# A change to a kernel

A Trainium2 kernel in Tile. Each change is traced through the code before it is run; then its result is given, and at the end why.

## The inputs

The reference program's inputs, by name, type and shape:

~~~text
x: float32 [2708, 128]
adj: float32 [2708, 2708]
L0_gnn_W: float32 [128, 128]
L0_gnn_b: float32 [128]
L1_gnn_W: float32 [128, 128]
L1_gnn_a: float32 [1, 256]
L2_gnn_weight: float32 [128, 128]
L2_gnn_bias: float32 [128]
L3_gnn_node_weight: float32 [256, 128]
L3_gnn_node_bias: float32 [128]
L3_gnn_edge_weight: float32 [128, 128]
L3_gnn_edge_bias: float32 [128]
~~~

## The kernel

This version passes the check below. Parts that the changes do not touch are left out, as marked.

~~~python
from contextlib import ExitStack
import concourse.bass as bass
import concourse.tile as tile
from concourse import mybir
# ... lines 5 to 10 stand in the diff
N = 2708
F = 128
P = 128
NT = (N + P - 1) // P
# ... lines 15 to 21 stand in the diff
LN_EPS = 1e-5
def rows(t):
    return min(P, N - t * P)
def width(b):
    return min(BW, N - b * BW)
def tiles(b):
    return range(b * (BW // P), min(NT, (b + 1) * (BW // P)))
@with_exitstack
def kernel_body(
    ctx: ExitStack,
    tc: tile.TileContext,
    xT: bass.AP,
    adjT: bass.AP,
    w0T: bass.AP,
    b0: bass.AP,
    w1: bass.AP,
    w1T: bass.AP,
    a1: bass.AP,
    w2T: bass.AP,
    b2: bass.AP,
    w3n: bass.AP,
    b3n: bass.AP,
    w3e: bass.AP,
    b3e: bass.AP,
    outT: bass.AP,
):
    nc = tc.nc
    const = ctx.enter_context(tc.tile_pool(name="const", bufs=1))
    res_pool = ctx.enter_context(tc.tile_pool(name="res", bufs=1))
    big = ctx.enter_context(tc.tile_pool(name="big", bufs=1))
    blk = ctx.enter_context(tc.tile_pool(name="blk", bufs=2))
    col = ctx.enter_context(tc.tile_pool(name="col", bufs=1))
    psum = ctx.enter_context(tc.tile_pool(name="psum", bufs=1, space=bass.MemoryType.PSUM))
    ident = const.tile([P, P], F32, tag="ident", name="ident")
    make_identity(nc, ident)
    ones = const.tile([P, P], F32, tag="ones", name="ones")
    nc.gpsimd.memset(ones, 1.0)
    mean_w = const.tile([P, P], F32, tag="mean_w", name="mean_w")
# ... lines 60 to 65 stand in the diff
        t = const.tile(shape, F32, tag=name, name=name)
        nc.scalar.dma_start(out=t, in_=src)
        return t
    w0T_s = load_const(w0T, [P, F], "w0T_s")
    nc.scalar.dma_start(out=x[:, :N], in_=xT)
    b0_s = load_const(b0, [P, 1], "b0_s")
    w1ext = const.tile([P, F + 2], F32, tag="w1ext", name="w1ext")
    nc.scalar.dma_start(out=w1ext[:, :F], in_=w1)
    w1T_s = load_const(w1T, [P, F], "w1T_s")
    a1_s = load_const(a1, [P, 2], "a1_s")
    w2T_s = load_const(w2T, [P, F], "w2T_s")
    b2_s = load_const(b2.partition_broadcast(P), [P, F], "b2_s")
    w3_s = const.tile([P, 3 * F], F32, tag="w3_s", name="w3_s")
    nc.scalar.dma_start(out=w3_s[:, :F], in_=w3n[:F, :])
    nc.scalar.dma_start(out=w3_s[:, F : 2 * F], in_=w3n[F:, :])
    nc.scalar.dma_start(out=w3_s[:, 2 * F :], in_=w3e)
    b3n_s = load_const(b3n.partition_broadcast(P), [P, F], "b3n_s")
    b3e_s = load_const(b3e.partition_broadcast(P), [P, F], "b3e_s")
    def acc_tile(b, name):
        return psum.tile([P, BW], F32, tag=f"acc{b}", name=name)
    def ps_tile(name):
        return psum.tile([P, BW], F32, tag="ps", name=name, bufs=2)
    def big_tile(tag, name, node_major=True, bufs=1):
        shape = [P, NT, F] if node_major else [P, NP]
        return big.tile(shape, F32, tag=tag, name=name, bufs=bufs)
    def bslice(b):
        return slice(b * BW, b * BW + width(b))
    resident = {}
    def stream_pool():
        return tc.tile_pool(name="stream", bufs=3)
    def a_row(pool, k):
        if k in resident:
            return resident[k]
        if k < RES:
            t = res_pool.tile([P, N], F32, tag=f"res{k}", name=f"res{k}")
            resident[k] = t
        else:
            t = pool.tile([P, N], F32, tag="as", name=f"as{k}")
        nc.sync.dma_start(out=t[: rows(k), :], in_=adjT[k * P : k * P + rows(k), :])
        return t
    def column_sums(dst, sq, b, w_col):
        for t in tiles(b):
            o = t * P - b * BW
            nc.tensor.matmul(dst[:, t : t + 1], lhsT=sq[:, o : o + P], rhs=w_col, start=True, stop=True)
    def square_block(src, b, name):
        sq = blk.tile([P, BW], F32, tag="sq", name=name)
        w = width(b)
        if w % P:
            nc.gpsimd.memset(sq[:, w : len(tiles(b)) * P], 0.0)
        nc.scalar.activation(sq[:, :w], src, AF.Square)
        return sq
    def bcast_block(src, b, name):
        ps = ps_tile(name)
        for t in tiles(b):
            o = t * P - b * BW
            nc.tensor.transpose(ps[:, o : o + P], src[:, t : t + 1].to_broadcast([P, P]), ident)
        return ps
    def node_major_products(rhs, n, evict):
        per = BW // n
        for t0 in range(0, NT, per):
            m = min(per, NT - t0)
            ps = ps_tile(f"nm{t0}")
            for u in range(m):
                nc.tensor.matmul(
                    ps[:, u * n : (u + 1) * n],
# ... lines 131 to 135 left out
            evict(t0, m, ps[:, : m * n].rearrange("p (u n) -> p u n", n=n))
    def layernorm(s, emit=None):
        st = acc_tile(0, "ln_st")
        for b in range(NB):
            w, cs = width(b), bslice(b)
            pm = ps_tile(f"mean{b}")
            nc.tensor.matmul(pm[:, :w], lhsT=mean_w, rhs=s[:, cs], start=True, stop=True)
            nc.vector.tensor_sub(s[:, cs], s[:, cs], pm[:, :w])
            sq = square_block(s[:, cs], b, f"lnsq{b}")
            column_sums(st, sq, b, mean_w[:, 0:1])
        rstd = col.tile([P, NT], F32, tag="rstd", name="rstd")
        nc.scalar.activation(rstd, st[:, :NT], AF.Sqrt, bias=eps_c)
        nc.vector.reciprocal(rstd, rstd)
        for b in range(NB):
            w, cs = width(b), bslice(b)
            pr = bcast_block(rstd, b, f"lnr{b}")
            nc.vector.tensor_mul(x[:, cs], s[:, cs], pr[:, :w])
            if emit is not None:
                emit(cs)
    def c_tile(name, n=NT):
        return col.tile([P, n], F32, tag=name, name=name)
    def clipped_norm(name, src, n=NT):
        t = c_tile(name, n)
        nc.vector.tensor_scalar(t, src, MIN_NORM2, None, op0=ALU.max)
        nc.scalar.activation(t, t, AF.Sqrt)
        return t
    def proj_scale(name, norm, n=NT):
        t = c_tile(name, n)
        nc.vector.tensor_scalar(t, norm, MAXNORM, None, op0=ALU.max)
        nc.vector.reciprocal(t, t)
        nc.vector.tensor_scalar(t, t, MAXNORM, None, op0=ALU.mult)
        return t
    def artanh(name, z0):
        z = c_tile(name + "z")
        nc.vector.tensor_scalar(z, z0, 1.0 - 1e-07, None, op0=ALU.min)
        lg = c_tile(name + "l")
        nc.vector.tensor_scalar(lg, z, -1.0, 1.0, op0=ALU.mult, op1=ALU.add)
        nc.vector.reciprocal(lg, lg)
        nc.vector.scalar_tensor_tensor(lg, z, 1.0, lg, op0=ALU.add, op1=ALU.mult)
        nc.scalar.activation(lg, lg, AF.Ln)
        w = c_tile(name + "w")
        nc.vector.tensor_mul(w, z, z)
        ser = c_tile(name + "s")
        nc.vector.tensor_scalar(ser, w, 1.0 / 19.0, None, op0=ALU.mult)
        for d in (17, 15, 13, 11, 9, 7, 5, 3):
            nc.vector.scalar_tensor_tensor(ser, ser, 1.0 / d, w, op0=ALU.add, op1=ALU.mult)
        nc.vector.scalar_tensor_tensor(ser, ser, 1.0, z, op0=ALU.add, op1=ALU.mult)
        nc.vector.scalar_tensor_tensor(ser, z, 0.3, ser, op0=ALU.is_lt, op1=ALU.mult)
        nc.vector.tensor_scalar(w, z, 0.3, 0.5, op0=ALU.is_ge, op1=ALU.mult)
        nc.vector.tensor_mul(lg, lg, w)
        nc.vector.tensor_add(ser, ser, lg)
        return ser
    def divided(name, a, b, n=NT):
        t = c_tile(name, n)
        nc.vector.reciprocal(t, b)
        nc.vector.tensor_mul(t, a, t)
        return t
    def multiplied(name, a, b, n=NT):
# ... lines 194 to 199 stand in the diff
            at = a_row(sp, k)
            kw = rows(k)
            for b in range(NB):
                nc.tensor.matmul(
                    deg[b][0:1, : width(b)],
                    lhsT=ones[:kw, 0:1],
                    rhs=at[:kw, bslice(b)],
# ... lines 207 to 212 stand in the diff
        for b in range(NB):
            nc.vector.tensor_copy(deg_row[0:1, bslice(b)], deg[b][0:1, : width(b)])
            for t in tiles(b):
                nc.tensor.matmul(
                    dps[:, t : t + 1],
                    lhsT=deg_row[0:1, t * P : (t + 1) * P],
                    rhs=ones[0:1, 0:1],
# ... lines 220 to 225 stand in the diff
        nc.vector.tensor_scalar(dbad, dcol, 0.0, None, op0=ALU.is_equal)
        nc.vector.tensor_add(dcol, dcol, dbad)
        nc.scalar.activation(dcol, dcol, AF.Sqrt)
        nc.vector.reciprocal(dcol, dcol)
        nc.vector.tensor_scalar(dbad, dbad, -1.0, 1.0, op0=ALU.mult, op1=ALU.add)
        nc.vector.tensor_mul(dcol, dcol, dbad)
        z = big_tile("z0", "z_l0")
        def evict_z(t0, m, ps):
            nc.vector.tensor_mul(
                z[:, t0 : t0 + m, :], ps, dcol[:, t0 : t0 + m].unsqueeze(2).to_broadcast([P, m, F])
            )
        node_major_products(w0T_s, F, evict_z)
        acc = [acc_tile(b, f"a0_{b}") for b in range(NB)]
        for k in range(NT):
            at = a_row(sp, k)
            kw = rows(k)
            for b in range(NB):
                nc.tensor.matmul(
                    acc[b][:, : width(b)],
                    lhsT=z[:kw, k, :],
                    rhs=at[:kw, bslice(b)],
                    start=(k == 0),
                    stop=False,
                    skip_group_check=True,
                )
        for b in range(NB):
            for t in tiles(b):
                o, kw = t * P - b * BW, rows(t)
                nc.tensor.matmul(
                    acc[b][:, o : o + kw],
                    lhsT=z[:kw, t, :],
                    rhs=ident[:kw, :kw],
                    start=False,
                    stop=(t == tiles(b)[-1]),
                    skip_group_check=True,
                )
        d_all = big_tile("z1", "d_all", node_major=False)
        s = big_tile("z2", "s0", node_major=False)
        for b in range(NB):
            w, cs = width(b), bslice(b)
            pd = bcast_block(dcol, b, f"db{b}")
            nc.scalar.copy(d_all[:, cs], pd[:, :w])
            nc.vector.tensor_mul(s[:, cs], acc[b][:, :w], d_all[:, cs])
            nc.vector.scalar_tensor_tensor(s[:, cs], s[:, cs], b0_s, x[:, cs], op0=ALU.add, op1=ALU.add)
        layernorm(s)
    pw = ps_tile("pw")
    nc.tensor.matmul(pw[:, :2], lhsT=w1T_s, rhs=a1_s, start=True, stop=True)
    nc.vector.tensor_copy(w1ext[:, F : F + 2], pw[:, :2])
    w_col = w1ext[:, F : F + 1]
    w_row = w1ext[:, F + 1 : F + 2]
    xw = big_tile("z0", "xw")
    rc = col.tile([P, NT, 2], F32, tag="rc", name="rc")
    def evict_xw(t0, m, ps):
# ... lines 279 to 369 stand in the diff
            at = a_row(sp, k)
            kw = rows(k)
            for b in range(NB):
                nc.tensor.matmul(
                    acc[b][:, : width(b)],
                    lhsT=u_sb[:kw, k, :],
                    rhs=at[:kw, bslice(b)],
# ... lines 377 to 383 stand in the diff
        layernorm(s)
        st = acc_tile(0, "xn_st")
        for b in range(NB):
            sq = square_block(x[:, bslice(b)], b, f"xsq{b}")
            column_sums(st, sq, b, ones[:, 0:1])
        xn = clipped_norm("xn", st[:, :NT])
        mx = big_tile("z0", "mx")
        tmp = big_tile("z2", "l2_tmp")
        def evict_mx(t0, m, ps):
            nc.vector.tensor_copy(mx[:, t0 : t0 + m, :], ps)
            nc.scalar.activation(tmp[:, t0 : t0 + m, :], ps, AF.Square)
        node_major_products(w2T_s, F, evict_mx)
        y = const.tile([P, F], F32, tag="y", name="y")
        ysq = const.tile([P, F], F32, tag="ysq", name="ysq")
        y2 = c_tile("y2", 1)
        nc.vector.tensor_mul(ysq, b2_s, b2_s)
        nc.vector.tensor_reduce(y2, ysq, AX.X, ALU.add)
        bn = clipped_norm("bn", y2, 1)
        bt = c_tile("bt", 1)
        nc.scalar.activation(bt, bn, AF.Tanh)
        bs = multiplied("bs", divided("bq", bt, bn, 1), proj_scale("bp", bt, 1), 1)
        nc.vector.tensor_scalar(y, b2_s, bs, None, op0=ALU.mult)
        nc.vector.tensor_mul(ysq, y, y)
        nc.vector.tensor_reduce(y2, ysq, AX.X, ALU.add)
        mx2 = c_tile("mx2")
        nc.vector.tensor_reduce(mx2, tmp, AX.X, ALU.add)
        mxy = c_tile("mxy")
        nc.vector.tensor_mul(tmp, mx, y.unsqueeze(1).to_broadcast([P, NT, F]))
        nc.vector.tensor_reduce(mxy, tmp, AX.X, ALU.add)
        mxn = clipped_norm("mxn", mx2)
        arg = multiplied("arg", divided("ratio", mxn, xn), artanh("at", xn))
        th = c_tile("th")
        nc.scalar.activation(th, arg, AF.Tanh)
        pj = proj_scale("pj", th)
        alpha = multiplied("alpha", divided("tq", th, mxn), pj)
        rn = multiplied("rn", th, pj)
        x2 = multiplied("x2", rn, rn)
        xy1 = multiplied("xy1", mxy, alpha)
        nc.vector.tensor_scalar(xy1, xy1, 2.0, 1.0, op0=ALU.mult, op1=ALU.add)
        dn = c_tile("dn")
        nc.vector.scalar_tensor_tensor(dn, x2, y2, xy1, op0=ALU.mult, op1=ALU.add)
        nc.vector.tensor_scalar(dn, dn, MIN_NORM, None, op0=ALU.max)
        nc.vector.reciprocal(dn, dn)
        ca = c_tile("ca")
        nc.vector.scalar_tensor_tensor(ca, xy1, y2, alpha, op0=ALU.add, op1=ALU.mult)
        nc.vector.tensor_mul(ca, ca, dn)
        cb = c_tile("cb")
        nc.vector.tensor_scalar(cb, x2, -1.0, 1.0, op0=ALU.mult, op1=ALU.add)
        nc.vector.tensor_mul(cb, cb, dn)
        h = big_tile("z1", "h")
        for t in range(NT):
            nc.scalar.activation(h[:, t, :], mx[:, t, :], AF.Copy, scale=ca[:, t : t + 1])
            nc.vector.scalar_tensor_tensor(
                h[:, t, :], y, cb[:, t : t + 1], h[:, t, :], op0=ALU.mult, op1=ALU.add
            )
        h2 = c_tile("h2")
        nc.scalar.activation(tmp, h, AF.Square)
        nc.vector.tensor_reduce(h2, tmp, AX.X, ALU.add)
# ... lines 442 to 445 left out
        fac = multiplied("fac", divided("lq", artanh("at", pn), pn), hp)
        nc.vector.tensor_mul(h, h, fac.unsqueeze(2).to_broadcast([P, NT, F]))
        acc = [acc_tile(b, f"a2_{b}") for b in range(NB)]
        for k in range(NT):
            at = a_row(sp, k)
            kw = rows(k)
            for b in range(NB):
                nc.tensor.matmul(
                    acc[b][:, : width(b)],
                    lhsT=h[:kw, k, :],
                    rhs=at[:kw, bslice(b)],
                    start=(k == 0),
                    stop=(k == NT - 1),
                )
        s = big_tile("z2", "s2", node_major=False)
        su = ps_tile("su")
        for b in range(NB):
            w, cs = width(b), bslice(b)
            sq = square_block(acc[b][:, :w], b, f"usq{b}")
            column_sums(su, sq, b, ones[:, 0:1])
            nc.vector.tensor_scalar(s[:, cs], acc[b][:, :w], 0.0, None, op0=ALU.max)
            sq = square_block(s[:, cs], b, f"rsq{b}")
            column_sums(su[:, NT : 2 * NT], sq, b, ones[:, 0:1])
        un = clipped_norm("un", su[:, :NT])
        vr = clipped_norm("vr", su[:, NT : 2 * NT])
        ut_ = c_tile("utanh")
# ... lines 472 to 476 left out
        nc.vector.tensor_mul(c1, c1, divided("ul", artanh("at", upn), upn))
        vn = multiplied("vn", c1, vr)
        nc.vector.tensor_scalar(vn, vn, MIN_NORM, None, op0=ALU.max)
        vt = c_tile("vt")
# ... lines 481 to 483 left out
        for b in range(NB):
            w, cs = width(b), bslice(b)
            pg = bcast_block(g, b, f"pg{b}")
            nc.vector.tensor_mul(s[:, cs], s[:, cs], pg[:, :w])
            nc.vector.tensor_add(s[:, cs], s[:, cs], x[:, cs])
        layernorm(s)
        prods = [big_tile(tag, f"prod{n}") for n, tag in enumerate(("z0", "z1", "z2"))]
        def evict_p(t0, m, ps):
            for n, eng in enumerate((nc.vector.tensor_copy, nc.scalar.copy, nc.vector.tensor_copy)):
                eng(prods[n][:, t0 : t0 + m, :], ps[:, :, n * F : (n + 1) * F])
        node_major_products(w3_s, 3 * F, evict_p)
        bsum = const.tile([P, F], F32, tag="bsum", name="bsum")
        nc.vector.tensor_add(bsum, b3n_s, b3e_s)
        with tc.tile_pool(name="l3", bufs=2) as mp:
            acc = [acc_tile(b, f"a3_{b}") for b in range(NB)]
            for k in range(NT):
                at = a_row(sp, k)
                kw = rows(k)
                pos = mp.tile([P, N], F32, tag="pos", name=f"pos{k}")
                neg = mp.tile([P, N], F32, tag="neg", name=f"neg{k}")
                dg = mp.tile([P, P], F32, tag="dg", name=f"dg{k}")
                nc.vector.tensor_scalar(pos[:kw, :], at[:kw, :], 0.0, None, op0=ALU.is_gt)
                nc.vector.tensor_scalar(neg[:kw, :], at[:kw, :], 0.0, None, op0=ALU.is_lt)
                nc.vector.tensor_mul(dg[:kw, :kw], at[:kw, k * P : k * P + kw], ident[:kw, :kw])
                for n, m in ((2, at), (0, pos), (1, neg)):
                    for b in range(NB):
                        nc.tensor.matmul(
# ... lines 511 to 515 left out
                            skip_group_check=True,
# ... lines 517 to 519 left out
                nc.tensor.matmul(
# ... lines 521 to 525 left out
                    skip_group_check=True,
                )
            s = mp.tile([P, N], F32, tag="pos", name="s3")
            for b in range(NB):
                cs = bslice(b)
# ... lines 531 to 567 left out
~~~

## The check

Each version is built for the chip and then run in the instruction-level simulator with its race detector on. The run must end, and the outputs must be finite and agree with the reference within bounds. A version can fail by a data race, a semaphore race, a deadlock, NaN or inf, wrong values, a read of memory that it has not written, or a refusal by the build. The simulator fills memory that was never written with NaN and refuses most reads of bytes that still belong to an earlier tile. Tile gives a tile its slot at its first write; tiles of one tag take their slots in the order in which the code first writes them, while other ready work may be reordered; a deadlock over slots is found when the kernel is built.

## Change 1, to the kernel above

~~~diff
--- before.py
+++ after.py
@@ -5,6 +5,8 @@
 from concourse.masks import make_identity
 from concourse._compat import with_exitstack
 F32 = mybir.dt.float32
+BF16 = mybir.dt.bfloat16
+I32 = mybir.dt.int32
 AF = mybir.ActivationFunctionType
 ALU = mybir.AluOpType
 AX = mybir.AxisListType
@@ -15,7 +17,15 @@
 NP = NT * P
 BW = 512
 NB = (N + BW - 1) // BW
-RES = 6
+RES = 4
+HALF = N // 2
+SB = 18
+NF = (N + SB - 1) // SB
+NFE = NF + 1
+CAP = 126
+DSTEP = CAP // SB
+GM = 26
+BIG = 3.0e38
 MAXNORM = 1.0 - 0.004
 MIN_NORM = 1e-15
 MIN_NORM2 = 1e-30
@@ -60,6 +70,35 @@
     nc.gpsimd.memset(mean_w, 1.0 / F)
     eps_c = const.tile([P, 1], F32, tag="eps", name="eps_c")
     nc.gpsimd.memset(eps_c, LN_EPS)
+    ones_b = const.tile([P, P], BF16, tag="ones_b", name="ones_b")
+    nc.gpsimd.memset(ones_b, 1.0)
+    upper = const.tile([P, P], BF16, tag="upper", name="upper")
+    nc.gpsimd.memset(upper, 1.0)
+    nc.gpsimd.affine_select(
+        out=upper, in_=upper, compare_op=ALU.is_ge, fill=0.0, base=-1, pattern=[[1, P]], channel_multiplier=-1
+    )
+    iota_i = const.tile([P, P * 2], I32, tag="iota_i", name="iota_i")
+    def iota(name, n, base, step, channel):
+        nc.gpsimd.iota(iota_i[:, :n], pattern=[[step, n]], base=base, channel_multiplier=channel)
+        t = const.tile([P, n], F32, tag=name, name=name)
+        nc.gpsimd.tensor_copy(t, iota_i[:, :n])
+        return t
+    iota_f = iota("iota_f", NFE, 0, 1, 0)
+    iota_sb = iota("iota_sb", NFE, 0, SB, 0)
+    iota_0 = iota("iota_0", P, 0, 1, 0)
+    iota_1 = iota("iota_1", GM, 1, 1, 0)
+    node2 = iota("node2", NT, 0, 2 * P, 2)
+    node_z = iota("node_z", NT, -N, P, 1)
+    unit0 = iota("unit0", 2, 0, -1, 1)
+    nc.gpsimd.tensor_scalar(unit0, unit0, 0.0, None, op0=ALU.is_equal)
+    valid = const.tile([P, NT], F32, tag="valid", name="valid")
+    nc.gpsimd.tensor_scalar(valid, node_z, 0.0, None, op0=ALU.is_lt)
+    pad_big = const.tile([P, NT], F32, tag="pad_big", name="pad_big")
+    nc.gpsimd.tensor_scalar(pad_big, node_z, 0.0, None, op0=ALU.is_ge)
+    nc.gpsimd.tensor_scalar(pad_big, pad_big, 1.0e30, None, op0=ALU.mult)
+    neg_sum = const.tile([P, NT], F32, tag="neg_sum", name="neg_sum")
+    nc.gpsimd.memset(neg_sum, 0.0)
+    row_sum = const.tile([P, NT], F32, tag="row_sum", name="row_sum")
     x = const.tile([P, NP], F32, tag="x", name="x")
     nc.gpsimd.memset(x[:, N:], 0.0)
     def load_const(src, shape, name):
@@ -194,6 +233,91 @@
         t = c_tile(name, n)
         nc.vector.tensor_mul(t, a, b)
         return t
+    def dense_attention(u_sb, xw, rc, w_row, w_col):
+        with tc.tile_pool(name="l1", bufs=2) as lp, tc.tile_pool(name="slices", bufs=NT - RES) as slp:
+            steps = [(b, j) for b in range(NB) for j in range(NT)]
+            den, den_t, rb = {}, {}, {}
+            slices, uacc = {}, {}
+            def leaky_exp(t):
+                nc.vector.scalar_tensor_tensor(t, t, 0.01, t, op0=ALU.mult, op1=ALU.max)
+                nc.scalar.activation(t, t, AF.Exp)
+            def prepare(i):
+                b, j = steps[i]
+                w, jw = width(b), rows(j)
+                if j == 0:
+                    pr = ps_tile(f"rb{b}")
+                    nc.tensor.matmul(
+                        pr[:, :w], lhsT=w_row.to_broadcast([P, P]), rhs=x[:, bslice(b)], start=True, stop=True
+                    )
+                    rb[b] = lp.tile([P, BW], F32, tag="rb", name=f"rb{b}")
+                    nc.scalar.copy(rb[b][:, :w], pr[:, :w])
+                pc = ps_tile(f"pc{i}")
+                nc.tensor.matmul(
+                    pc[:, :jw], lhsT=w_col.to_broadcast([P, P]), rhs=x[:, j * P : j * P + jw], start=True, stop=True
+                )
+                d = lp.tile([P, NT, P], F32, tag="den", name=f"den{i}")
+                for k in range(NT):
+                    nc.scalar.activation(d[:, k, :jw], pc[:, :jw], AF.Identity, bias=rc[:, k, 1:2])
+                leaky_exp(d[:, :, :jw])
+                den[i] = d
+                dt = lp.tile([P, BW], F32, tag="den_t", name=f"den_t{i}")
+                nc.scalar.activation(dt[:jw, :w], rb[b][:jw, :w], AF.Identity, bias=rc[:jw, j, 0:1])
+                leaky_exp(dt[:jw, :w])
+                den_t[i] = dt
+            def numerator(i):
+                b, j = steps[i]
+                w, jw = width(b), rows(j)
+                d = den.pop(i)
+                num = acc_tile(i % 4, f"num{i}")
+                for k in range(NT):
+                    kw = rows(k)
+                    if k < RES:
+                        rhs = resident[k][:kw, bslice(b)]
+                    else:
+                        if j == 0:
+                            slices[k] = slp.tile([P, BW], F32, tag="sl", name=f"sl{b}_{k}")
+                            nc.sync.dma_start(
+                                out=slices[k][:kw, :w], in_=adjT[k * P : k * P + kw, bslice(b)]
+                            )
+                        rhs = slices[k][:kw, :w]
+                    nc.tensor.matmul(num[:jw, :w], lhsT=d[:kw, k, :jw], rhs=rhs, start=(k == 0), stop=(k == NT - 1))
+                dt = den_t.pop(i)
+                att = lp.tile([P, BW], F32, tag="att", name=f"att{i}")
+                inv = lp.tile([P, BW], F32, tag="inv", name=f"inv{i}")
+                nc.vector.tensor_scalar(inv[:jw, :w], num[:jw, :w], 0.0, None, op0=ALU.is_equal)
+                nc.vector.tensor_add(inv[:jw, :w], num[:jw, :w], inv[:jw, :w])
+                nc.vector.scalar_tensor_tensor(
+                    att[:jw, :w], num[:jw, :w], 0.0, dt[:jw, :w], op0=ALU.not_equal, op1=ALU.mult
+                )
+                nc.vector.reciprocal(inv[:jw, :w], inv[:jw, :w])
+                nc.vector.tensor_mul(att[:jw, :w], att[:jw, :w], inv[:jw, :w])
+                return att
+            def aggregate(i, att):
+                b, j = steps[i]
+                w, jw = width(b), rows(j)
+                if j == 0:
+                    uacc[b] = acc_tile(4 + b % 2, f"uacc{b}")
+                nc.tensor.matmul(
+                    uacc[b][:, :w], lhsT=xw[:jw, j, :], rhs=att[:jw, :w], start=(j == 0), stop=(j == NT - 1)
+                )
+                if j == NT - 1:
+                    ut = lp.tile([P, BW], F32, tag="ut", name=f"ut{b}", bufs=1)
+                    nc.vector.tensor_copy(ut[:, :w], uacc.pop(b)[:, :w])
+                    pu = ps_tile(f"pu{b}")
+                    for t in tiles(b):
+                        o, kw = t * P - b * BW, rows(t)
+                        nc.tensor.transpose(pu[:kw, o : o + P], ut[:, o : o + kw], ident)
+                        nc.vector.tensor_copy(u_sb[:kw, t, :], pu[:kw, o : o + P])
+            prepare(0)
+            pending = None
+            for i in range(len(steps)):
+                if i + 1 < len(steps):
+                    prepare(i + 1)
+                att = numerator(i)
+                if pending is not None:
+                    aggregate(*pending)
+                pending = (i, att)
+            aggregate(*pending)
     with stream_pool() as sp:
         deg = [acc_tile(b, f"deg{b}") for b in range(NB)]
         for k in range(NT):
@@ -207,6 +331,10 @@
                     start=(k == 0),
                     stop=(k == NT - 1),
                 )
+            below = blk.tile([P, N], BF16, tag="below", name=f"below{k}", bufs=1)
+            nc.scalar.activation(
+                below[:kw, :], at[:kw, :], AF.Relu, scale=-1.0, accum_out=neg_sum[:kw, k : k + 1]
+            )
         deg_row = big_tile("z1", "deg_row", node_major=False)
         nc.gpsimd.memset(deg_row[0:1, N:], 1.0)
         dps = ps_tile("dps")
@@ -220,6 +348,7 @@
                     start=True,
                     stop=True,
                 )
+        nc.vector.tensor_copy(row_sum, dps[:, :NT])
         dcol = c_tile("dcol")
         dbad = c_tile("dbad")
         nc.vector.tensor_scalar(dcol, dps[:, :NT], 1.0, None, op0=ALU.add)
@@ -279,91 +408,324 @@
         nc.vector.tensor_copy(xw[:, t0 : t0 + m, :], ps[:, :, :F])
         nc.scalar.copy(rc[:, t0 : t0 + m, :], ps[:, :, F : F + 2])
     node_major_products(w1ext, F + 2, evict_xw)
-    u_sb = big_tile("z1", "u_sb")
-    with tc.tile_pool(name="l1", bufs=2) as lp, tc.tile_pool(name="slices", bufs=NT - RES) as slp:
-        steps = [(b, j) for b in range(NB) for j in range(NT)]
-        den, den_t, rb = {}, {}, {}
-        slices, uacc = {}, {}
-        def leaky_exp(t):
-            nc.vector.scalar_tensor_tensor(t, t, 0.01, t, op0=ALU.mult, op1=ALU.max)
-            nc.scalar.activation(t, t, AF.Exp)
-        def prepare(i):
-            b, j = steps[i]
-            w, jw = width(b), rows(j)
-            if j == 0:
-                pr = ps_tile(f"rb{b}")
-                nc.tensor.matmul(
-                    pr[:, :w], lhsT=w_row.to_broadcast([P, P]), rhs=x[:, bslice(b)], start=True, stop=True
-                )
-                rb[b] = lp.tile([P, BW], F32, tag="rb", name=f"rb{b}")
-                nc.scalar.copy(rb[b][:, :w], pr[:, :w])
-            pc = ps_tile(f"pc{i}")
-            nc.tensor.matmul(
-                pc[:, :jw], lhsT=w_col.to_broadcast([P, P]), rhs=x[:, j * P : j * P + jw], start=True, stop=True
-            )
-            d = lp.tile([P, NT, P], F32, tag="den", name=f"den{i}")
+    xw_d = tc.dram_tile([NP, F], F32, name="xw_d")
+    nc.sync.dma_start(out=xw_d.rearrange("(t p) f -> p t f", p=P), in_=xw)
+    r_c = c_tile("r_c")
+    nc.vector.tensor_copy(r_c, rc[:, :, 1])
+    e1 = c_tile("e1")
+    e2 = c_tile("e2")
+    gj = c_tile("gj")
+    nc.scalar.activation(e1, r_c, AF.Exp)
+    nc.scalar.activation(e2, r_c, AF.Exp, scale=0.01)
+    nc.scalar.activation(gj, rc[:, :, 0], AF.Exp, scale=0.99)
+    negc = c_tile("negc")
+    nc.vector.tensor_scalar(negc, rc[:, :, 0], -1.0, None, op0=ALU.mult)
+    nc.vector.tensor_add(negc, negc, pad_big)
+    r_b = big_tile("z2", "r_b", node_major=False)
+    q_b = big_tile("z1", "q_b", node_major=False)
+    for b in range(NB):
+        w, cs = width(b), bslice(b)
+        pr = bcast_block(r_c, b, f"rb{b}")
+        nc.vector.tensor_copy(r_b[:, cs], pr[:, :w])
+        nc.scalar.activation(q_b[:, cs], pr[:, :w], AF.Exp, scale=0.99)
+    flag_i = col.tile([1, 1], I32, tag="flag_i", name="flag_i")
+    with tc.tile_pool(name="grp", bufs=1) as gp:
+        w_all = gp.tile([P, GM, P], F32, tag="w_all", name="w_all")
+        xw_g = gp.tile([P, GM, F], F32, tag="xw_g", name="xw_g")
+        suf0 = gp.tile([1, N], F32, tag="suf0", name="suf0")
+        ks = gp.tile([P, GM, 3], F32, tag="ks", name="ks")
+        js = gp.tile([P, GM, 3], F32, tag="js", name="js")
+        inval = gp.tile([P, GM], F32, tag="inval", name="inval")
+        row_i = gp.tile([P, 2, GM], I32, tag="row_i", name="row_i")
+        xw_i = gp.tile([P, GM], I32, tag="xw_i", name="xw_i")
+        with tc.tile_pool(name="sort", bufs=1) as st_p:
+            def srt(shape, name, dt=F32, bufs=1, tag=None):
+                return st_p.tile(shape, dt, tag=tag or name, name=name, bufs=bufs)
+            rank_ps = ps_tile("rank_ps")
+            for t in range(NT):
+                kw = rows(t)
+                o = t * P
+                cm = srt([P, NP], f"cm{t}", BF16, 2, "cm")
+                dg = srt([P, P], f"dgc{t}", BF16, 2, "dgc")
+                rk = r_c[:kw, t : t + 1]
+                nc.gpsimd.memset(cm[:kw, N:], 0.0)
+                if t:
+                    nc.vector.tensor_scalar(cm[:kw, :o], r_b[:kw, :o], rk, None, op0=ALU.is_gt)
+                if o + P < N:
+                    nc.vector.tensor_scalar(
+                        cm[:kw, o + P : N], r_b[:kw, o + P : N], rk, None, op0=ALU.is_ge
+                    )
+                nc.vector.scalar_tensor_tensor(
+                    dg[:kw, :kw], r_b[:kw, o : o + kw], rk, upper[:kw, :kw], op0=ALU.is_ge, op1=ALU.mult
+                )
+                nc.vector.scalar_tensor_tensor(
+                    cm[:kw, o : o + kw], r_b[:kw, o : o + kw], rk, dg[:kw, :kw], op0=ALU.is_gt, op1=ALU.max
+                )
+                for s in range(NT):
+                    nc.tensor.matmul(
+                        rank_ps[:, s : s + 1],
+                        lhsT=cm[:kw, s * P : (s + 1) * P],
+                        rhs=ones_b[:kw, 0:1],
+                        start=(t == 0 and s == 0),
+                        stop=(t == NT - 1),
+                        skip_group_check=True,
+                    )
+            rank = srt([P, NT], "rank")
+            nc.vector.tensor_add(rank, rank_ps[:, :NT], pad_big)
+            thr_ps = ps_tile("thr_ps")
+            for t in range(NT):
+                oh = srt([P, NF], f"ohr{t}", F32, 3, "ohr")
+                nc.vector.tensor_scalar(
+                    oh, iota_sb[:, :NF], rank[:, t : t + 1], r_c[:, t : t + 1], op0=ALU.is_equal, op1=ALU.mult
+                )
+                nc.tensor.matmul(thr_ps[:, :NF], lhsT=ones, rhs=oh, start=(t == 0), stop=(t == NT - 1))
+            thr = srt([P, NF], "thr")
+            nc.vector.tensor_copy(thr, thr_ps[:, :NF])
+            nc.vector.memset(thr[:, 0:1], -BIG)
+            cj = srt([P, NT, NF], "cj", BF16)
+            jc_ps = ps_tile("jc_ps")
+            for t in range(NT):
+                nc.vector.tensor_scalar(cj[:, t, :], thr, negc[:, t : t + 1], None, op0=ALU.is_gt)
+                nc.tensor.matmul(jc_ps[:, :NF], lhsT=ones_b, rhs=cj[:, t, :], start=(t == 0), stop=(t == NT - 1))
+            jc = srt([P, NFE + DSTEP], "jc")
+            nc.vector.memset(jc[:, NF:], float(N))
+            nc.vector.tensor_copy(jc[:, :NF], jc_ps[:, :NF])
+            fj = srt([P, NT], "fj")
+            nc.vector.tensor_reduce(fj, cj, AX.X, ALU.add)
+            nc.vector.tensor_scalar(fj, fj, -1.0, float(NF - 1), op0=ALU.mult, op1=ALU.add)
+            step = srt([P, DSTEP, NF], "step")
+            lim = srt([P, NF], "lim")
+            nc.vector.tensor_scalar(lim, jc[:, :NF], float(CAP), None, op0=ALU.add)
+            for d in range(DSTEP):
+                nc.vector.tensor_tensor(step[:, d, :], jc[:, d + 1 : d + 1 + NF], lim, op=ALU.is_le)
+            nxt = srt([P, NFE], "nxt")
+            nc.vector.tensor_reduce(nxt[:, :NF], step.rearrange("p d f -> p f d"), AX.X, ALU.add)
+            okb = srt([P, 1], "okb")
+            nc.vector.tensor_reduce(okb, nxt[:, :NF], AX.X, ALU.min)
+            nc.vector.memset(nxt[:, NF:], 0.0)
+            nc.vector.tensor_add(nxt, nxt, iota_f)
+            nc.vector.tensor_scalar(nxt, nxt, float(NF), None, op0=ALU.min)
+            v = srt([P, GM + 1], "v")
+            nc.vector.memset(v[:, 0:1], 0.0)
+            for g in range(GM):
+                junk = srt([P, NFE], f"jk{g}", F32, 2, "jk")
+                nc.vector.scalar_tensor_tensor(
+                    junk,
+                    iota_f,
+                    v[:, g : g + 1],
+                    nxt,
+                    op0=ALU.is_equal,
+                    op1=ALU.mult,
+                    accum_out=v[:, g + 1 : g + 2],
+                )
+            good = srt([P, NT], "good")
+            tmpg = srt([P, NT], "tmpg")
+            nc.vector.tensor_scalar(good, row_sum, 1e-10, None, op0=ALU.is_ge)
+            nc.vector.scalar_tensor_tensor(good, row_sum, 1e10, good, op0=ALU.is_le, op1=ALU.mult)
+            for i in range(2):
+                nc.vector.scalar_tensor_tensor(good, rc[:, :, i], 10.0, good, op0=ALU.is_le, op1=ALU.mult)
+                nc.vector.scalar_tensor_tensor(good, rc[:, :, i], -10.0, good, op0=ALU.is_ge, op1=ALU.mult)
+            nc.vector.tensor_scalar(tmpg, neg_sum, 0.0, None, op0=ALU.is_le)
+            nc.vector.tensor_mul(good, good, tmpg)
+            nc.vector.tensor_scalar(good, good, okb, None, op0=ALU.mult)
+            nc.vector.tensor_scalar(okb, v[:, GM : GM + 1], float(NF), None, op0=ALU.is_equal)
+            nc.vector.tensor_scalar(good, good, okb, 0.0, op0=ALU.mult, op1=ALU.is_gt)
+            nc.vector.tensor_mul(good, good, valid)
+            gs = srt([P, 1], "gs")
+            nc.vector.tensor_reduce(gs, good, AX.X, ALU.add)
+            gps = ps_tile("gps")
+            nc.tensor.matmul(gps[0:1, 0:1], lhsT=gs, rhs=ones[:, 0:1], start=True, stop=True)
+            nc.vector.tensor_scalar(flag_i, gps[0:1, 0:1], float(N), None, op0=ALU.not_equal)
+            grid = [P, NT, GM]
+            def over_t(x):
+                return x.unsqueeze(1).to_broadcast(grid)
+            def over_g(x):
+                return x.unsqueeze(2).to_broadcast(grid)
+            vs = srt([P, GM + 1], "vs")
+            dv = srt([P, GM], "dv")
+            nc.vector.tensor_scalar(vs, v, float(SB), None, op0=ALU.mult)
+            nc.vector.memset(dv[:, 0:1], 0.0)
+            nc.vector.tensor_sub(dv[:, 1:], vs[:, 1:GM], vs[:, : GM - 1])
+            gk = srt([P, NT], "gk")
+            qk = srt([P, NT], "qk")
+            c3 = srt(grid, "c3")
+            nc.vector.tensor_tensor(c3, over_t(vs[:, :GM]), over_g(rank), op=ALU.is_le)
+            nc.vector.tensor_reduce(gk, c3, AX.X, ALU.add)
+            nc.vector.tensor_mul(c3, c3, over_t(dv))
+            nc.vector.tensor_reduce(qk, c3, AX.X, ALU.add)
+            nc.vector.tensor_sub(qk, rank, qk)
+            nc.vector.tensor_scalar(qk, qk, 2.0, None, op0=ALU.add)
+            gjn = srt([P, NT], "gjn")
+            mj = srt([P, NT], "mj")
+            ohg = srt(grid, "ohg", BF16)
+            nc.vector.tensor_tensor(c3, over_t(v[:, :GM]), over_g(fj), op=ALU.is_le)
+            nc.vector.tensor_reduce(gjn, c3, AX.X, ALU.add)
+            nc.vector.tensor_mul(gjn, gjn, valid)
+            nc.vector.tensor_tensor(ohg, over_t(iota_1[:, :GM]), over_g(gjn), op=ALU.is_equal)
+            t_a = BW // GM
+            parts = [(0, t_a), (t_a, NT)]
+            pos = srt(grid, "pos")
+            run = srt([P, NT, GM], "run")
+            for n, (ta, tb) in enumerate(parts):
+                tot = acc_tile(2 * n, f"tot{n}")
+                low = acc_tile(2 * n + 1, f"low{n}")
+                nn = (tb - ta) * GM
+                rhs = ohg[:, ta:tb, :].rearrange("p t g -> p (t g)")
+                nc.tensor.matmul(tot[:, :nn], lhsT=ones_b, rhs=rhs, start=True, stop=True)
+                nc.tensor.matmul(low[:, :nn], lhsT=upper, rhs=rhs, start=True, stop=True)
+                for t in range(ta, tb):
+                    o = (t - ta) * GM
+                    if t == 0:
+                        nc.vector.memset(run[:, 0, :], 0.0)
+                    if t + 1 < NT:
+                        nc.vector.tensor_add(run[:, t + 1, :], run[:, t, :], tot[:, o : o + GM])
+                nc.vector.tensor_add(
+                    pos[:, ta:tb, :], low[:, :nn].rearrange("p (t g) -> p t g", g=GM), run[:, ta:tb, :]
+                )
+            nc.vector.tensor_mul(pos, pos, ohg)
+            nc.vector.tensor_reduce(mj, pos, AX.X, ALU.add)
+            nc.vector.tensor_scalar(mj, mj, 2.0, None, op0=ALU.add)
+            vk = srt([P, NT, GM, 3], "vk")
+            vj = srt([P, NT, GM, 3], "vj")
+            nc.vector.tensor_tensor(c3, over_t(iota_1[:, :GM]), over_g(gk), op=ALU.is_equal)
+            for n, val in enumerate((node2, e1, e2)):
+                nc.vector.tensor_mul(vk[:, :, :, n], c3, over_g(val))
+            for n, val in enumerate((node_z, gj)):
+                nc.vector.tensor_mul(vj[:, :, :, n], ohg, over_g(val))
+            nc.vector.tensor_copy(vj[:, :, :, 2], ohg)
+            kps = ps_tile("kps")
+            jps = ps_tile("jps")
+            for dst, sl, val in ((kps, qk, vk), (jps, mj, vj)):
+                for t in range(NT):
+                    oh = srt([P, P], f"ohs{t}", F32, 3, "ohs")
+                    nc.vector.tensor_scalar(oh, iota_0, sl[:, t : t + 1], None, op0=ALU.is_equal)
+                    nc.tensor.matmul(
+                        dst[:, : 3 * GM],
+                        lhsT=oh,
+                        rhs=val[:, t, :, :].rearrange("p g n -> p (g n)"),
+                        start=(t == 0),
+                        stop=(t == NT - 1),
+                    )
+            nc.vector.tensor_copy(ks, kps[:, : 3 * GM].rearrange("p (g n) -> p g n", n=3))
+            nc.vector.tensor_copy(js, jps[:, : 3 * GM].rearrange("p (g n) -> p g n", n=3))
+            for h in range(2):
+                fi = srt([P, GM], f"fi{h}", F32, 2, "fi")
+                nc.vector.tensor_scalar(fi, ks[:, :, 0], float(h), 0.0, op0=ALU.add, op1=ALU.max)
+                nc.vector.tensor_scalar(row_i[:, h, :], fi, float(2 * N - 1), None, op0=ALU.min)
+            fj_i = srt([P, GM], "fj_i")
+            nc.vector.tensor_scalar(fj_i, js[:, :, 0], float(N), 0.0, op0=ALU.add, op1=ALU.max)
+            nc.vector.tensor_scalar(xw_i, fj_i, float(N), None, op0=ALU.min)
+            nc.vector.tensor_scalar(inval, js[:, :, 2], -1.0, 1.0, op0=ALU.mult, op1=ALU.add)
+            sc = srt([P, GM], "sc")
+            nc.vector.tensor_scalar(sc, ks[:, :, 1], -1.0, unit0[:, 0:1], op0=ALU.mult, op1=ALU.add)
+            bi = srt([P, GM], "bi")
+            nc.vector.tensor_scalar(bi, ks[:, :, 2], unit0[:, 1:2], None, op0=ALU.add)
+            nc.vector.tensor_copy(w_all[:, :, 0], sc)
+            nc.vector.tensor_copy(w_all[:, :, 1], bi)
+            for g in range(GM):
+                pg = ps_tile(f"gb{g}")
+                nc.tensor.transpose(pg[:, :P], js[:, g, 1:2].to_broadcast([P, P]), ident)
+                nc.scalar.activation(
+                    w_all[:, g, 2:], pg[:, 2:P], AF.Relu, scale=sc[:, g : g + 1], bias=bi[:, g : g + 1]
+                )
+                nc.gpsimd.indirect_dma_start(
+                    out=xw_g[:, g, :],
+                    out_offset=None,
+                    in_=xw_d,
+                    in_offset=bass.IndirectOffsetOnAxis(ap=xw_i[:, g : g + 1], axis=0),
+                )
+        with tc.tile_pool(name="stream1", bufs=3) as sp:
+            tot = [acc_tile(b, f"t1_{b}") for b in range(NB)]
             for k in range(NT):
-                nc.scalar.activation(d[:, k, :jw], pc[:, :jw], AF.Identity, bias=rc[:, k, 1:2])
-            leaky_exp(d[:, :, :jw])
-            den[i] = d
-            dt = lp.tile([P, BW], F32, tag="den_t", name=f"den_t{i}")
-            nc.scalar.activation(dt[:jw, :w], rb[b][:jw, :w], AF.Identity, bias=rc[:jw, j, 0:1])
-            leaky_exp(dt[:jw, :w])
-            den_t[i] = dt
-        def numerator(i):
-            b, j = steps[i]
-            w, jw = width(b), rows(j)
-            d = den.pop(i)
-            num = acc_tile(i % 4, f"num{i}")
-            for k in range(NT):
+                at = a_row(sp, k)
                 kw = rows(k)
-                if k < RES:
-                    rhs = resident[k][:kw, bslice(b)]
-                else:
-                    if j == 0:
-                        slices[k] = slp.tile([P, BW], F32, tag="sl", name=f"sl{b}_{k}")
-                        nc.sync.dma_start(
-                            out=slices[k][:kw, :w], in_=adjT[k * P : k * P + kw, bslice(b)]
+                for b in range(NB):
+                    o = 32 * (b % 4)
+                    nc.tensor.matmul(
+                        tot[b][o : o + 1, : width(b)],
+                        lhsT=e1[:kw, k : k + 1],
+                        rhs=at[:kw, bslice(b)],
+                        start=(k == 0),
+                        stop=(k == NT - 1),
+                    )
+            for b in range(NB):
+                o = 32 * (b % 4)
+                nc.vector.tensor_copy(suf0[0:1, bslice(b)], tot[b][o : o + 1, : width(b)])
+        adj_h = adjT.rearrange("k (h w) -> (k h) w", h=2)
+        chunks = [(0, BW), (BW, 2 * BW), (2 * BW, HALF)]
+        with tc.tile_pool(name="main", bufs=1) as mp:
+            ut = mp.tile([P, NP], F32, tag="ut", name="ut")
+            nc.gpsimd.memset(ut[:, N:], 0.0)
+            for h in range(2):
+                h0 = h * HALF
+                uacc = [acc_tile(c, f"uacc{h}_{c}") for c in range(3)]
+                gat = {}
+                num_tags = [("acc3", 1), ("acc4", 1), ("acc5", 1), ("ps", 2), ("ps", 2)]
+                def gather(g):
+                    gat[g] = mp.tile([P, HALF], F32, tag="gat", name=f"gat{h}_{g}", bufs=4)
+                    nc.gpsimd.indirect_dma_start(
+                        out=gat[g],
+                        out_offset=None,
+                        in_=adj_h,
+                        in_offset=bass.IndirectOffsetOnAxis(ap=row_i[:, h, g : g + 1], axis=0),
+                    )
+                def aggregate(g, att):
+                    for c, (ca, cb) in enumerate(chunks):
+                        nc.tensor.matmul(
+                            uacc[c][:, : cb - ca],
+                            lhsT=xw_g[:, g, :],
+                            rhs=att[:, ca:cb],
+                            start=(g == 0),
+                            stop=(g == GM - 1),
                         )
-                    rhs = slices[k][:kw, :w]
-                nc.tensor.matmul(num[:jw, :w], lhsT=d[:kw, k, :jw], rhs=rhs, start=(k == 0), stop=(k == NT - 1))
-            dt = den_t.pop(i)
-            att = lp.tile([P, BW], F32, tag="att", name=f"att{i}")
-            inv = lp.tile([P, BW], F32, tag="inv", name=f"inv{i}")
-            nc.vector.tensor_scalar(inv[:jw, :w], num[:jw, :w], 0.0, None, op0=ALU.is_equal)
-            nc.vector.tensor_add(inv[:jw, :w], num[:jw, :w], inv[:jw, :w])
-            nc.vector.scalar_tensor_tensor(
-                att[:jw, :w], num[:jw, :w], 0.0, dt[:jw, :w], op0=ALU.not_equal, op1=ALU.mult
-            )
-            nc.vector.reciprocal(inv[:jw, :w], inv[:jw, :w])
-            nc.vector.tensor_mul(att[:jw, :w], att[:jw, :w], inv[:jw, :w])
-            return att
-        def aggregate(i, att):
-            b, j = steps[i]
-            w, jw = width(b), rows(j)
-            if j == 0:
-                uacc[b] = acc_tile(4 + b % 2, f"uacc{b}")
-            nc.tensor.matmul(
-                uacc[b][:, :w], lhsT=xw[:jw, j, :], rhs=att[:jw, :w], start=(j == 0), stop=(j == NT - 1)
-            )
-            if j == NT - 1:
-                ut = lp.tile([P, BW], F32, tag="ut", name=f"ut{b}", bufs=1)
-                nc.vector.tensor_copy(ut[:, :w], uacc.pop(b)[:, :w])
+                for g in range(3):
+                    gather(g)
+                nc.vector.memset(gat[0][0:2, :], 0.0)
+                nc.vector.tensor_copy(gat[0][0:1, :], suf0[0:1, h0 : h0 + HALF])
+                pending = None
+                for g in range(GM):
+                    if g + 3 < GM:
+                        gather(g + 3)
+                    ln_n = mp.tile([P, HALF], F32, tag="ln_n", name=f"ln{h}_{g}", bufs=2)
+                    att = mp.tile([P, HALF], F32, tag="att", name=f"att{h}_{g}", bufs=3)
+                    nc.vector.tensor_scalar(
+                        att, q_b[:, h0 : h0 + HALF], js[:, g, 1:2], 1.0, op0=ALU.mult, op1=ALU.max
+                    )
+                    for c, (ca, cb) in enumerate(chunks):
+                        tag, nb = num_tags[(3 * g + c) % 5]
+                        num = psum.tile([P, BW], F32, tag=tag, name=f"num{h}_{g}_{c}", bufs=nb)
+                        nc.tensor.matmul(
+                            num[:, : cb - ca], lhsT=w_all[:, g, :], rhs=gat[g][:, ca:cb], start=True, stop=True
+                        )
+                        if g + 1 < GM:
+                            nc.vector.tensor_copy(gat[g + 1][0:2, ca:cb], num[0:2, : cb - ca])
+                        nc.scalar.activation(
+                            ln_n[:, ca:cb],
+                            num[:, : cb - ca],
+                            AF.Ln,
+                            scale=js[:, g, 2:3],
+                            bias=inval[:, g : g + 1],
+                        )
+                    nc.scalar.activation(ln_n, ln_n, AF.Exp, scale=-1.0)
+                    nc.vector.tensor_mul(att, att, ln_n)
+                    if pending is not None:
+                        aggregate(*pending)
+                    pending = (g, att)
+                aggregate(*pending)
+                for c, (ca, cb) in enumerate(chunks):
+                    nc.vector.tensor_copy(ut[:, h0 + ca : h0 + cb], uacc[c][:, : cb - ca])
+            u_sb = big_tile("z2", "u_sb")
+            for b in range(NB):
                 pu = ps_tile(f"pu{b}")
                 for t in tiles(b):
                     o, kw = t * P - b * BW, rows(t)
-                    nc.tensor.transpose(pu[:kw, o : o + P], ut[:, o : o + kw], ident)
-                    nc.vector.tensor_copy(u_sb[:kw, t, :], pu[:kw, o : o + P])
-        prepare(0)
-        pending = None
-        for i in range(len(steps)):
-            if i + 1 < len(steps):
-                prepare(i + 1)
-            att = numerator(i)
-            if pending is not None:
-                aggregate(*pending)
-            pending = (i, att)
-        aggregate(*pending)
+                    nc.tensor.transpose(pu[:, o : o + P], ut[:, t * P : (t + 1) * P], ident)
+                    nc.vector.tensor_scalar(
+                        u_sb[:kw, t, :], pu[:kw, o : o + P], e2[:kw, t : t + 1], None, op0=ALU.mult
+                    )
+    flag = nc.values_load(flag_i, min_val=0, max_val=1)
+    with tc.If(flag > 0):
+        dense_attention(u_sb, xw, rc, w_row, w_col)
     with stream_pool() as sp:
         acc = [acc_tile(b, f"a1_{b}") for b in range(NB)]
         for k in range(NT):
@@ -377,7 +739,7 @@
                     start=(k == 0),
                     stop=(k == NT - 1),
                 )
-        s = big_tile("z2", "s1", node_major=False)
+        s = big_tile("z1", "s1", node_major=False)
         for b in range(NB):
             cs = bslice(b)
             nc.vector.tensor_add(s[:, cs], acc[b][:, : width(b)], x[:, cs])
~~~

### Trace

1. Hunks in order.
 - Constants: `RES` goes from 6 to 4; group sizes are added (SB 18, NF 151, NFE 152, CAP 126, DSTEP 7, GM 26, HALF 1354).
 - `const` pool: iota, mask and sum tiles.
 - The old attention becomes `dense_attention`, with pools `l1` and `slices`.
 - First stream loop: `below` in `blk`, accumulating into `neg_sum`; `row_sum` is copied from `dps`.
 - Layer 1: DRAM tile `xw_d`, tags z1/z2 for `q_b`/`r_b`, pools `grp`, `sort`, `stream1`, `main`, banks acc0..acc5 and ps; then `flag` and `tc.If`.
 - `s1` moves from z2 to z1.

2. Iotas. `iota_i` has 256 columns, and the largest request is 152. `unit0` is p-i compared with 0, so column 0 marks partition 0 and column 1 marks partition 1. `upper` keeps -1-p+j >= 0, so it is 1 for j > p. `neg_sum` is cleared before the partial write of the last tile (20 rows), so its pad rows are defined.

3. Big slots. z0 holds `xw`, which the dense path needs; it is reused only at `mx`. z1 holds `q_b`, last read in the second half's groups, then `s1`. z2 holds `r_b`, last read in the rank loop, then `u_sb`, which must outlive the If. Could `s1` overwrite `u_sb`? No: the move to z1 gives it another slot, and on one slot Tile would make its first write wait for `u_sb`'s last use.

4. Rank. `rank_ps[:, s : s + 1]` sets start only at t=0, s=0. Does that lose the other 21 columns? By the Trainium skill's PSUM page the first matmul clears the written bits of the whole bank over the quadrants written, here four; the other columns find clear bits and overwrite at t=0, then add. At t=0 columns 128..2707 are compared by `is_ge` and the diagonal through `dg`. At t=10 both sides are written. At t=21, o=2688, kw=20 and o+P=2816 is past N, so only the left side and the diagonal are written. Columns N..2815 are memset. Every column of `cm[:kw]` is written, and ties go by index.

5. Thresholds. `oh` picks the value of rank 18f, and the all-ones matmul broadcasts it. `jc` has 159 columns; the largest slice end is 7+151=158, and `memset(jc[:, NF:])` covers the tail. `fj` is the last block whose threshold is at most -c. A group takes at most 7 blocks (126 ranks) and at most 126 columns j. The chain reads `v[:, g]` and writes `v[:, g+1]`; at 151 `nxt` stays 151.

6. Slots. Pad nodes have rank 1e30, so `qk` matches no slot. For j, `gjn` is multiplied by `valid`, so pads have a zero `ohg`; their `mj` is 2, but their `vj` values are zero. For positions, t_a=19 and the parts hold 494 and 78 columns, each within a 512-column bank. `run[:, 19, :]` is written in part 0 from its own `tot`, before part 1 reads it. Real slots run from 2 to 127.

7. Unfilled slots. A missing k gives index h, a legal row of `adj_h`, and both weights are zero. A missing j gives js0=0, so `xw_i`=2708, inside `xw_d`'s 2816 rows; row 2708 comes from `x[:, N:]`, which is zero. There Ln sees 0*num+1, so the factor is 1 against a zero row. No uninitialised row enters a matmul.

8. Algebra. Rows 2 and up carry relu(e2 - e1*gj), row 0 carries gj times the running sum, and row 1 carries 1 times the low sum. The running sum starts as the total of e1*adj, so high terms keep e1*gj and low terms become e2. Columns 0 and 1 of `w_all` hold `sc` and `bi`, so `num[0:2]` is exactly the next group's pair, copied to `gat[g + 1][0:2]`. The common factor exp(0.01c) cancels and `e2` returns exp(0.01r) at the end. Does cancellation in the running sum hurt? Where the suffix is empty, c is below -max r, so its rounding error is scaled by gj to a small relative size.

9. Group loop. Each half issues gathers 0, 1 and 2. `memset(gat[0][0:2, :])` follows gather 0 on the same tile, so Tile orders the pair. At g=0 gather 3 takes the fourth slot; at g=1 gather 4 needs group 0's slot, read last by its three num matmuls, already issued. At g=25 no gather is made and the copy is skipped. Num tags cycle acc3, acc4, acc5, ps, ps; uacc holds acc0..acc2. Each num bank is freed by the copy and the Ln, neither of which waits on a later matmul. `att` has three slots for one pending. No slot cycle appears. For h=1 `uacc` waits for the copies into `ut`.

10. Single-row matmuls. `tot[b][o : o + 1]` starts at 0, 32, 64 or 96, the column tiles that the TensorE page of the Trainium skill names, each b in its own bank. The copy brings one partition to partition 0 of `suf0`; the six blocks cover 0..2707.

11. Operands. No VectorE instruction takes two PSUM inputs. GpSimd touches only SBUF and DRAM. Bf16 matmuls pair bf16 with bf16, and counts go to fp32 PSUM.

12. Space, with 32-byte rounding. const 23584, res 43392, big 33792, blk 9536: 110304. grp is 38592. main is 11264 + 9*5440 = 60224. These make 209120 before col. sort is about 53.4 KB, less than main. dense needs 40960 + 36864 without grp, so it is smaller too.
 col so far holds 8*96 + 192 + 32 = 992, giving 210112 against about 212992 (208 KiB). That const figure already includes the late `y`, `ysq`, `bsum`.
 If col's later tags are reserved from the start, the 42 or so printed ones and the seven small ones make about 4450, giving 213570, about 600 over. Without rounding, the same tags make about 212.4 KB, which fits. Some col tags are in left-out lines, and the point at which a pool reserves them is not shown, so no overflow can be established. This is the tightest place.

13. The If. `flag_i` is 1 when fewer than N nodes pass the tests. The dense path reads `resident[k]` for k<4, filled in the first stream, and 18 slices for k=4..21, matching `bufs=NT - RES`. `u_sb` is already written by the sparse path, so not taking the branch leaves it complete. If the flag is set by a zero or negative row sum, Ln could give NaN on the way; that depends on inputs not printed.

14. Order through DRAM: `xw_d` is a Tile tile, so its write and the gathers that read it are tracked. `adjT` is only read.

15. Weighing. No certain fault was found. The space total is the main risk, then non-finite intermediates on rejected inputs. The riskiest new access is the gathered tile's rows 0 and 1, closed by `nc.vector.tensor_copy(gat[g + 1][0:2, ca:cb], num[0:2, : cb - ca])`, which comes after that tile's gather in code order. The forecast is a pass, with a build refusal for space as the alternative.

Verdict before the run: it passes the check (chance of passing: 62 in 100).

### Result

The version was refused by the build.

~~~text
ValueError: Not enough space for pool "main" with 58.8125 kb per partition, max_allocated=0 in MemoryType.SB. There was 57.625 kb per partition left
  Pool allocated at kernel.py:656
  line 927, in kernel: kernel_body(tc, *args)
~~~

## Trying a fix

Step 12 computed `main` at 60224 bytes, the message's 58.8125 kb, and named space as the tightest place. Only 57.625 kb, 59008 bytes, was left, so `main` is 1216 bytes too large. One `att` buffer fewer frees 5440 bytes, and only one `att` is ever pending.

~~~diff
--- before.py
+++ after.py
@@ -688,5 +688,5 @@
                         gather(g + 3)
                     ln_n = mp.tile([P, HALF], F32, tag="ln_n", name=f"ln{h}_{g}", bufs=2)
-                    att = mp.tile([P, HALF], F32, tag="att", name=f"att{h}_{g}", bufs=3)
+                    att = mp.tile([P, HALF], F32, tag="att", name=f"att{h}_{g}", bufs=2)
                     nc.vector.tensor_scalar(
                         att, q_b[:, h0 : h0 + HALF], js[:, g, 1:2], 1.0, op0=ALU.mult, op1=ALU.max
~~~

`main` falls to 54784 bytes, 4224 below the space left. With two slots, the `att` of group g needs the slot of group g-2, whose `aggregate` was issued in iteration g-1, so no slot cycle forms, across the two halves included. The later pools run without `grp` and have more room. What remains is a fault the refusal hid, such as a non-finite value from `AF.Ln` or a wrong sum in the sorted path. Chance of passing: 77 in 100.

The patched version passed the check.

The run confirms that `main` now fits and that two `att` slots bring no deadlock or race; the patched version was not run on a chip. The patch cures the fault. A group's `att` now waits for the `aggregate` of two groups earlier, where with three slots it waited for that of three groups earlier. One `ln_n` slot fewer would free the same 5440 bytes, but that was not run.

## Why change 1 failed

The rule that decides is that the padded slots of all pools open together must fit in a partition, and it comes from the message. `const`, `res`, `big`, `blk` and `grp` are all still open around the new pool. Against about 208 KiB, the space that was left means some 5088 bytes for `col` and any other reserve, so the later `col` tags are likely charged already. Before the change, `l1` and `slices` opened with neither `grp` nor `main` beside them.

On a chip. The build refuses this version, so no program exists and nothing reaches a chip.

The trace in hindsight. Step 12 had the case and let it go. With its count of `col` tags it reached "giving 213570, about 600 over". That count of "42 or so printed ones" is high: print shows 37 tags of 96 bytes, and five names used beside left-out lines (`pn`, `hp`, `upn`, `c1`, `g`) would likely make up the rest. It then wrote "Without rounding, the same tags make about 212.4 KB, which fits" and "no overflow can be established".

Dropping the rounding was unjustified, since SBUF tiles are padded to 32 bytes per partition. Counting `col` only as far as written (992) assumed that a pool grows as the code runs. Yet `col` is entered at the top and stays open, and any left-out tag could only add to an excess already shown. The padded sum of the printed tags alone, 209120 + 3968 = 213088, exceeded the limit of about 212,800 by about 300 bytes, so the forecast should have been a refusal.

Step 15 ranked it only as an alternative. The risk in step 13, Ln of a zero or negative `num` on rejected inputs, could not show in the refused version. The patched version ran with finite outputs on the check's inputs, which does not settle it for others.

To carry over. When a change opens large nested pools beside pools held for the whole kernel, add every tag of every open pool, padded to 32 bytes and including tags first used later. If that padded sum exceeds the limit, forecast a refusal.
